# A change to a kernel

A Trainium2 kernel in Tile for eight cores. Each change is traced through the code before it is run; then its result is given, and at the end why.

## The inputs

From the reference program:

~~~python
kernel_name = 'mk_vit_tower_d1_tok_img256_4c2545'
~~~

The reference program's inputs, by name, type and shape, before any split over the cores:

~~~text
x: bfloat16 [16, 3, 512, 512]
L0_tok_W: bfloat16 [256, 768]
L0_tok_b: bfloat16 [256]
L0_attn_w_qkv: bfloat16 [256, 768]
L0_attn_w_out: bfloat16 [256, 256]
L0_attn_b_out: bfloat16 [256]
L0_attn_kan_a: bfloat16 [256]
L0_attn_kan_b: bfloat16 [256]
L0_ffn_sW1: bfloat16 [256, 256]
L0_ffn_sb1: bfloat16 [256]
L0_ffn_sW2: bfloat16 [256, 128]
L0_ffn_sb2: bfloat16 [128]
L0_ffn_sW3: bfloat16 [128, 256]
L0_ffn_sb3: bfloat16 [256]
L0_ffn_eW1: bfloat16 [4, 256, 128]
L0_ffn_eb1: bfloat16 [4, 128]
L0_ffn_eW2: bfloat16 [4, 128, 64]
L0_ffn_eb2: bfloat16 [4, 64]
L0_ffn_eW3: bfloat16 [4, 64, 256]
L0_ffn_eb3: bfloat16 [4, 256]
L0_ffn_gW: bfloat16 [256, 4]
L0_ffn_gb: bfloat16 [4]
~~~

## The kernel

This version passes the check below. Lines that stand in the diff are not repeated here, as marked.

~~~python
# ... lines 1 to 3 stand in the diff
from concourse import bass, mybir
F32 = mybir.dt.float32
BF16 = mybir.dt.bfloat16
F16 = mybir.dt.float16
I16 = mybir.dt.int16
ACTF = mybir.ActivationFunctionType
ALU = mybir.AluOpType
AX = mybir.AxisListType
PSUM = bass.MemoryType.PSUM
NTOK = 1024
# ... lines 14 to 58 stand in the diff
        ident[p, 1, 128 + p] = 1.0
    sel = np.zeros((5, 2, 128), np.float32)
    for e in range(4):
        sel[e, e // 2, (e % 2) * 64:(e % 2) * 64 + 64] = 1.0
    mag = np.full((1, 2, 128), 3072.0, np.float32)
    for p in range(128):
        if (p // 32) % 2 == 0:
# ... lines 66 to 82 stand in the diff
        t = {}
        shapes = dict(ru=F16, rv=F16, rr=BF16, mask=F32, rep=BF16, ident=BF16, sel=BF16, mag=F16)
        for n, d in shapes.items():
            a = cs[n]
            t[n] = C.tile(list(a.shape), d, name="c_" + n)
            nc.gpsimd.dma_start(out=t[n][:], in_=nc.inline_tensor(a, name="tab_" + n)[:, :])
        self.t = t
        self.id3 = t["ident"][:].rearrange("p (t f) -> p t f", t=2)
        self.ones256 = C.tile([128, 128], BF16, name="ones256")
        nc.vector.memset(self.ones256[:], 1.0 / 256.0)
        self.ones32 = C.tile([128, 32], BF16, name="ones32")
        nc.vector.memset(self.ones32[:], 1.0)
        self.onesr = C.tile([1, 128], BF16, name="onesr")
        nc.vector.memset(self.onesr[:], 1.0)
        self.row4096 = C.tile([1, 512], F16, name="row4096")
        nc.vector.memset(self.row4096[:], 4096.0)
        self.epst = C.tile([128, 1], F32, name="epst")
        nc.vector.memset(self.epst[:], EPS)
        self.lncs = C.tile([128, 1], F32, name="lncs")
        nc.vector.memset(self.lncs[:], float(np.log(CSC / WSC)))
        def vec(name, pat, shape, **kw):
            b = C.tile(shape, BF16, name="b_" + name)
            nc.gpsimd.dma_start(out=b[:], in_=pat)
            f = C.tile(shape, F32, name="f_" + name)
            nc.gpsimd.tensor_copy(f[:], b[:])
            return f
        with nc.allow_non_contiguous_dma("small bias vectors"):
            self.tokb = vec("tokb", ins["L0_tok_b"][:].rearrange("(t p) -> p t", p=128), [128, 2])
            self.bout = vec("bout", ins["L0_attn_b_out"][:].rearrange("(t p) -> p t", p=128), [128, 2])
            self.sb1 = vec("sb1", ins["L0_ffn_sb1"][:].rearrange("(t p) -> p t", p=128), [128, 2])
            self.sb2 = vec("sb2", ins["L0_ffn_sb2"][:].rearrange("(t p) -> p t", p=128), [128, 1])
            self.eb1 = vec("eb1", ins["L0_ffn_eb1"][:, :].rearrange("e p -> p e"), [128, 4])
            self.eb2 = vec("eb2", ins["L0_ffn_eb2"][:, :].rearrange("(r e) f -> (e f) r", e=2), [128, 2])
        self.wt = C.tile([128, 16, 2, 128], BF16, name="wt")
        with self.tc.sbuf_pool(name="wtmp", bufs=1) as W:
            wn = W.tile([128, 2, 768], BF16, name="wn")
            nc.sync.dma_start(out=wn[:], in_=ins["L0_tok_W"][:, :].rearrange("(t p) k -> p t k", p=128))
            w2 = W.tile([128, 2, 16, 128], BF16, name="w2")
            nc.gpsimd.memset(w2[:], 0.0)
            for et in range(2):
                src = wn[:, et, :].rearrange("p (r x) -> p x r", x=16)
                nc.vector.tensor_copy(w2[:, et, :, 0:48], src)
                nc.gpsimd.tensor_copy(w2[:, et, :, 64:112], src)
            idn = self.id3[:, 0, 0:128]
            for q in range(4):
                ps = self.pd()
                pb = ps[:].bitcast(BF16).rearrange("p (x t f) -> p x t f", x=4, t=2)
                for x in range(4):
                    for et in range(2):
                        nc.tensor.transpose(pb[:, x, et, :], w2[:, et, 4 * q + x, :], idn)
                nc.vector.tensor_copy(self.wt[:, 4 * q:4 * q + 4, :, :], pb)
            wq = W.tile([128, 2, 768], BF16, name="wq")
            nc.sync.dma_start(out=wq[:], in_=ins["L0_attn_w_qkv"][:, :].rearrange("(t p) k -> p t k", p=128))
            self.wqd = C.tile([128, 2, 4, 2, 2, 32], F16, name="wqd")
            self.wkd = C.tile([128, 2, 4, 2, 2, 32], F16, name="wkd")
            self.wk = C.tile([128, 2, 256], F16, name="wk")
            self.wv = C.tile([128, 2, 256], F16, name="wv")
            for et in range(2):
                nc.vector.tensor_scalar_mul(self.wk[:, et, :], wq[:, et, 256:512], WSC)
                nc.vector.tensor_scalar_mul(self.wv[:, et, :], wq[:, et, 512:768], WSC)
                for m in range(2):
                    for dst, off in ((self.wqd, 0), (self.wkd, 256)):
                        nc.vector.tensor_scalar_mul(
                            dst[:, et, :, :, m, :].rearrange("p h j d -> p (h j) d"),
                            wq[:, et, off:off + 256].rearrange("p (h d) -> p h d", d=32), WSC)
        def wload(name, pat, shape):
            b = C.tile(shape, BF16, name="w_" + name)
            nc.gpsimd.dma_start(out=b[:], in_=pat)
            return b
        self.wo = wload("wo", ins["L0_attn_w_out"][:, :].rearrange("(t p) k -> p t k", p=128), [128, 2, 256])
        self.sw1 = wload("sw1", ins["L0_ffn_sW1"][:, :].rearrange("(t p) k -> p t k", p=128), [128, 2, 256])
        self.sw2 = wload("sw2", ins["L0_ffn_sW2"][:, :].rearrange("(t p) k -> p t k", p=128), [128, 2, 128])
        self.sw3 = wload("sw3", ins["L0_ffn_sW3"][:, :], [128, 256])
        self.ew1 = C.tile([128, 4, 2, 128], BF16, name="ew1")
        self.ew2 = C.tile([128, 4, 64], BF16, name="ew2")
        self.ew3 = C.tile([128, 2, 256], BF16, name="ew3")
        for e in range(4):
            nc.gpsimd.dma_start(out=self.ew1[:, e, :, :], in_=ins["L0_ffn_eW1"][e, :, :].rearrange("(t p) k -> p t k", p=128))
            nc.gpsimd.dma_start(out=self.ew2[:, e, :], in_=ins["L0_ffn_eW2"][e, :, :])
            nc.gpsimd.dma_start(out=self.ew3[64 * (e % 2):64 * (e % 2) + 64, e // 2, :], in_=ins["L0_ffn_eW3"][e, :, :])
        self.gw = wload("gw", ins["L0_ffn_gW"][:, :].rearrange("(t p) k -> p t k", p=128), [128, 2, 4])
        self.gb = wload("gb", ins["L0_ffn_gb"][:].rearrange("(o k) -> o k", o=1), [1, 4])
        self.b3 = C.tile([5, 256], BF16, name="b3")
        nc.gpsimd.dma_start(out=self.b3[0:4, :], in_=ins["L0_ffn_eb3"][:, :])
        nc.gpsimd.dma_start(out=self.b3[4:5, :], in_=ins["L0_ffn_sb3"][:].rearrange("(o k) -> o k", o=1))
        self.kan_weights()
# ... lines 169 to 187 stand in the diff
                        n = tA + tB + tC
                        x = 1 if n % 2 == 0 else 0
# ... lines 190 to 211 stand in the diff
        nc = self.nc
        xt = self.xt[b]
        for et in range(2):
            ps = [self.pd(), self.pd()]
            for px in range(16):
                for half in range(2):
                    r = slice(64 * half, 64 * half + 48)
                    nc.tensor.matmul(ps[half][:].rearrange("p (n w) -> p n w", n=16),
# ... lines 220 to 277 stand in the diff
                kt = 2 * p2 + i
# ... lines 279 to 290 stand in the diff
                hp = 2 * hp2 + i
                o = pc[:, CW * i:CW * i + CW]
                for et in range(2):
# ... lines 294 to 467 stand in the diff
                ts_ = slice(128 * n, 128 * n + 128)
                o = ps[:, 256 * i:256 * i + 256]
                nc.tensor.matmul(o, lhsT=s2[:, ts_], rhs=self.sw3[:], start=True, stop=False)
# ... lines 471 to 522 stand in the diff
        tc, nc = self.tc, self.nc
        grp = [list(range(8))]
# ... lines 525 to 531 stand in the diff
                eng = nc.sync if r % 2 == 0 else nc.scalar
                eng.dma_start(out=self.out[2 * r + b, :, :].rearrange("(n p) e -> p n e", p=128),
                              in_=every[r, :, :].rearrange("p (n e) -> p n e", n=8))
def body(tc, ins, out, dev=False):
    K(tc, ins, out, dev).run()
def kernel(tc, ins, outs):
    body(tc, ins, outs[0])
~~~

## The check

Each version is built for the chip and then run in the instruction-level simulator with its race detector on. The run must end, and the outputs must be finite and agree with the reference within bounds. A version can fail by a data race, a semaphore race, a deadlock, NaN or inf, wrong values, a read of memory that it has not written, or a refusal by the build. The simulator fills memory that was never written with NaN and refuses most reads of bytes that still belong to an earlier tile. Tile gives a tile its slot at its first write; tiles of one tag take their slots in the order in which the code first writes them, while other ready work may be reordered; a deadlock over slots is found when the kernel is built.

## Change 1, to the kernel above

~~~diff
--- before.py
+++ after.py
@@ -1,3 +1,5 @@
+import itertools
+from collections import deque
 import numpy as np
 import ml_dtypes
 import concourse.tile as tile
@@ -14,45 +16,41 @@
 CW = 512
 CSC = 65536.0 / (4.0 * np.pi)
 WSC = 16.0
-MR = 1.5 * 2.0**23 * 1024.0
+MR = 1.5 * 2.0**23 * 2048.0
 SINSC = float(2.0 * np.pi / 65536.0 * (1.0 - 1e-6))
 PSC = 32.0 ** -0.5
 EPS = 1e-5
 def input_shard_spec():
     return {"x": (("core_a", "core_b", "hbm"), None, None, None)}
 def _consts():
-    ru = np.zeros((128, 128), np.float32)
-    rv = np.zeros((128, 2, 64), np.float32)
+    ru = np.zeros((128, 2, 128), np.float32)
+    rv = np.zeros((128, 64), np.float32)
     for j in range(4):
         for g in range(8):
-            for u in range(16):
-                tA, i = divmod(u, 8)
-                c = g * 16 + u
-                ru[32 * j + g, c] = 33.0
-                ru[32 * j + 8 + g, c] = 33.0 + 64.0 * i
-            for v in range(16):
-                tB, bq = divmod(v, 8)
-                c = (g % 4) * 16 + v
-                rv[32 * j + g, g // 4, c] = 2.0 + 4.0 * bq
-                rv[32 * j + 8 + g, g // 4, c] = 2.0 + 4.0 * bq
+            for u in range(32):
+                c = (g % 4) * 32 + u
+                ru[32 * j + g, g // 4, c] = 17.0
+                ru[32 * j + 8 + g, g // 4, c] = 17.0 + 32.0 * (u % 16)
+            for v in range(8):
+                c = g * 8 + v
+                rv[32 * j + g, c] = 2.0 + 4.0 * (v % 4)
+                rv[32 * j + 8 + g, c] = 2.0 + 4.0 * (v % 4)
         for c in range(128):
-            ru[32 * j + 16, c] = 3076.0 if (c % 16) < 8 else 3072.0
+            ru[32 * j + 16, :, c] = 3076.0 if (c % 32) < 16 else 3072.0
         for c in range(64):
-            rv[32 * j + 16, :, c] = 3076.0 if (c % 16) < 8 else 3072.0
-    rr = np.zeros((128, 2, 2, 32), np.float32)
+            rv[32 * j + 16, c] = 3076.0 if (c % 8) < 4 else 3072.0
+    rr = np.zeros((128, 2, 32), np.float32)
     for p in range(128):
-        sp, g4 = p // 64, (p % 64) // 16
         for s in range(2):
-            for i in range(2):
-                rr[p, s, i, 8 * (2 * s + sp) + 4 * i + g4] = 1.0
-    mask = np.zeros((128, 4, 16), np.float32)
+            rr[p, s, 16 * s + p // 8] = 1.0
+    mask = np.zeros((128, 4, 8), np.float32)
     for p in range(128):
-        mask[p, (p // 16) % 4, :] = 1.0
-    rep = np.zeros((8, 2, 128), np.float32)
-    for i in range(8):
+        mask[p, p // 32, :] = 1.0
+    rep = np.zeros((16, 2, 128), np.float32)
+    for i in range(16):
         for t in range(2):
-            for g in range(8):
-                rep[i, t, g * 16 + t * 8 + i] = 1.0
+            for g in range(4):
+                rep[i, t, g * 32 + t * 16 + i] = 1.0
     ident = np.zeros((128, 2, 256), np.float32)
     for p in range(128):
         ident[p, 0, p] = 1.0
@@ -66,17 +64,22 @@
             mag[0, 1, p] = 3076.0
     h = np.float16
     bf = ml_dtypes.bfloat16
-    return dict(ru=ru.astype(h), rv=rv.reshape(128, 128).astype(h), rr=rr.reshape(128, 128).astype(bf),
-                mask=mask.reshape(128, 64).astype(np.float32), rep=rep.reshape(8, 256).astype(bf),
-                ident=ident.reshape(128, 512).astype(bf), sel=sel.reshape(5, 256).astype(bf),
-                mag=mag.reshape(1, 256).astype(h))
+    return dict(ident=ident.reshape(128, 512).astype(bf), mag=mag.reshape(1, 256).astype(h),
+                ru=ru.reshape(128, 256).astype(h), rv=rv.astype(h), rr=rr.reshape(128, 64).astype(bf),
+                mask=mask.reshape(128, 32).astype(np.float32), rep=rep.reshape(16, 256).astype(bf),
+                sel=sel.reshape(5, 256).astype(bf))
 class K:
     def __init__(self, tc, ins, out, dev):
         self.tc, self.nc, self.ins, self.out, self.dev = tc, tc.nc, ins, out, dev
+        self.lag = deque()
     def pa(self):
         return self.psa.tile([128, 1024], F32, name="pa")
     def pd(self):
         return self.psd.tile([128, 512], F32, name="pd")
+    def pump(self, n=1):
+        for _ in range(n):
+            if self.lag:
+                self.lag.popleft()()
     def setup(self):
         nc, ins, C = self.nc, self.ins, self.const
         cs = _consts()
@@ -169,19 +172,19 @@
     def kan_weights(self):
         nc, ins, C = self.nc, self.ins, self.const
         with self.tc.sbuf_pool(name="ktmp", bufs=1) as W:
-            ab = W.tile([8, 2, 16, 2], BF16, name="ab")
+            ab = W.tile([16, 2, 8, 2], BF16, name="ab")
             for n, k in enumerate(("L0_attn_kan_a", "L0_attn_kan_b")):
-                nc.sync.dma_start(out=ab[:, n, :, :].rearrange("p q r -> p (q r)"),
-                                  in_=ins[k][:].rearrange("(i w) -> i w", i=8))
-            fr = W.tile([8, 2, 2, 16], F32, name="fr")
+                nc.gpsimd.dma_start(out=ab[:, n, :, :].rearrange("p q r -> p (q r)"),
+                                    in_=ins[k][:].rearrange("(i w) -> i w", i=16))
+            fr = W.tile([16, 2, 2, 8], F32, name="fr")
             nc.vector.tensor_tensor(fr[:, 0, :, :], ab[:, :, :, 1], ab[:, :, :, 0], ALU.add)
             nc.vector.tensor_tensor(fr[:, 1, :, :], ab[:, :, :, 1], ab[:, :, :, 0], ALU.subtract)
-            fq = W.tile([8, 2, 2, 2, 8], F32, name="fq")
-            for b in range(8):
-                hi, lo = fr[:, :, :, 8 + b], fr[:, :, :, 7 - b]
+            fq = W.tile([16, 2, 2, 2, 4], F32, name="fq")
+            for b in range(4):
+                hi, lo = fr[:, :, :, 4 + b], fr[:, :, :, 3 - b]
                 nc.vector.tensor_tensor(fq[:, :, 0, :, b], hi, lo, ALU.add)
                 nc.vector.tensor_tensor(fq[:, :, 1, :, b], hi, lo, ALU.subtract)
-            gc = W.tile([8, 2, 2, 2, 8], BF16, name="gc")
+            gc = W.tile([16, 2, 2, 2, 4], BF16, name="gc")
             for tA in range(2):
                 for tC in range(2):
                     for tB in range(2):
@@ -190,22 +193,22 @@
                         nc.vector.tensor_scalar_mul(gc[:, tA, tC, tB, :], fq[:, tC, tB, x, :], 1.0 if n < 2 else -1.0)
             ps = self.pd()
             for tA in range(2):
-                nc.tensor.matmul(ps[:, 0:32], lhsT=self.t["rep"][:, 128 * tA:128 * tA + 128],
+                nc.tensor.matmul(ps[:, 0:16], lhsT=self.t["rep"][:, 128 * tA:128 * tA + 128],
                                  rhs=gc[:, tA, :, :, :].rearrange("p c b q -> p (c b q)"),
                                  start=(tA == 0), stop=(tA == 1))
-            self.wT = C.tile([128, 2, 64], BF16, name="wT")
+            self.wT = C.tile([128, 2, 32], BF16, name="wT")
             mk = self.t["mask"][:].rearrange("p (g v) -> p g v", g=4)
             for m in range(2):
-                src = ps[:, 16 * m:16 * m + 16].rearrange("p (o v) -> p o v", o=1).to_broadcast([128, 4, 16])
+                src = ps[:, 8 * m:8 * m + 8].rearrange("p (o v) -> p o v", o=1).to_broadcast([128, 4, 8])
                 nc.vector.tensor_tensor(self.wT[:, m, :].rearrange("p (g v) -> p g v", g=4), mk, src, ALU.mult)
     def load_x(self, b):
         nc = self.nc
-        xt = self.xp.tile([128, 16, 512], BF16, name="xt")
+        xt = self.big.tile([128, 16, 512], BF16, name="big")
         x = self.ins["x"]
         for half in range(2):
             for c in range(3):
                 src = x[b, c, 256 * half:256 * half + 256, :].rearrange("(n y) w -> y n w", y=16)
-                eng = nc.sync if (c % 2 == 0) else nc.scalar
+                eng = nc.scalar if (half == 1 and b == 0) else nc.sync
                 eng.dma_start(out=xt[64 * half + 16 * c:64 * half + 16 * c + 16, :, :], in_=src)
         self.xt[b] = xt
     def embed(self, b):
@@ -220,58 +223,88 @@
                                      lhsT=self.wt[r, px, et, :],
                                      rhs=xt[r, :, :].rearrange("p n (w x) -> p n w x", x=16)[:, :, :, px],
                                      start=(px == 0), stop=(px == 15))
+                if px % 4 == 3:
+                    yield
             for half in range(2):
                 sl = slice(CW * half, CW * half + CW)
                 nc.vector.tensor_scalar_add(self.h[b][:, et, sl], ps[half][:], self.tokb[:, et:et + 1])
-    def ln(self, b, c, bias, cdt):
+        yield
+    def ln(self, h, hb, n, bias, fast):
+        nc, wk = self.nc, self.work
+        nc.gpsimd.tensor_copy(hb, h)
+        yield
+        pm = self.pd()
+        for et in range(2):
+            nc.tensor.matmul(pm[:, 0:n], lhsT=self.ones256[:], rhs=hb[:, et, :], start=(et == 0), stop=(et == 1))
+        hc = wk.tile([128, 2, CW], F32, name="hc")
+        sq = wk.tile([128, 2, CW], BF16, name="sq")
+        for et in range(2):
+            nc.vector.tensor_tensor(hc[:, et, 0:n], h[:, et, :], pm[:, 0:n], ALU.subtract)
+            if fast:
+                nc.scalar.activation(sq[:, et, 0:n], hc[:, et, 0:n], ACTF.Square)
+            else:
+                nc.vector.tensor_tensor(sq[:, et, 0:n], hc[:, et, 0:n], hc[:, et, 0:n], ALU.mult)
+        for _ in range(3):
+            yield
+        pv = self.pd()
+        for et in range(2):
+            nc.tensor.matmul(pv[:, 0:n], lhsT=self.ones256[:], rhs=sq[:, et, 0:n], start=(et == 0), stop=(et == 1))
+        yield
+        lv = wk.tile([128, CW], F32, name="lv")
+        nc.scalar.activation(lv[:, 0:n], pv[:, 0:n], ACTF.Ln, bias=self.epst[:])
+        rs = wk.tile([128, CW], F32, name="rs")
+        if bias is None:
+            nc.scalar.activation(rs[:, 0:n], lv[:, 0:n], ACTF.Exp, scale=-0.5)
+        else:
+            nc.scalar.activation(rs[:, 0:n], lv[:, 0:n], ACTF.Exp, scale=-0.5, bias=bias[:])
+        yield
+        self.lnout = hc, rs
+    def ln1(self, b, c, fast):
         nc, wk = self.nc, self.work
         sl = slice(CW * c, CW * c + CW)
-        h = self.h[b][:, :, sl]
-        hb = self.hb[b][:, :, sl]
-        nc.gpsimd.tensor_copy(hb, h)
-        pm = self.pd()
+        hb = wk.tile([128, 2, CW], BF16, name="hb")
+        yield from self.ln(self.h[b][:, :, sl], hb[:], CW, self.lncs, fast)
+        hc, rs = self.lnout
+        xn = wk.tile([128, 2, CW], F16, name="xn", bufs=2)
         for et in range(2):
-            nc.tensor.matmul(pm[:], lhsT=self.ones256[:], rhs=self.hb[b][:, et, sl], start=(et == 0), stop=(et == 1))
-        hc = wk.tile([128, 2, CW], cdt, name="hc")
-        for et in range(2):
-            nc.vector.tensor_tensor(hc[:, et, :], self.h[b][:, et, sl], pm[:], ALU.subtract)
-        sq = wk.tile([128, 2, CW], BF16, name="sq")
-        nc.scalar.activation(sq[:], hc[:], ACTF.Square)
-        pv = self.pa()
-        for et in range(2):
-            nc.tensor.matmul(pv[:, 0:CW], lhsT=self.ones256[:], rhs=sq[:, et, :], start=(et == 0), stop=(et == 1))
-        lv = wk.tile([128, CW], F32, name="lv")
-        nc.scalar.activation(lv[:], pv[:, 0:CW], ACTF.Ln, bias=self.epst[:])
-        rs = wk.tile([128, CW], F32, name="rs")
-        if bias is None:
-            nc.scalar.activation(rs[:], lv[:], ACTF.Exp, scale=-0.5)
-        else:
-            nc.scalar.activation(rs[:], lv[:], ACTF.Exp, scale=-0.5, bias=bias[:])
-        return hc, rs
-    def qkv(self, b, c):
+            nc.vector.tensor_tensor(xn[:, et, :], hc[:, et, :], rs[:], ALU.mult)
+        self.xn[b, c] = xn
+        yield
+    def kproj(self, b, c, fast):
         nc, wk = self.nc, self.work
         sl = slice(CW * c, CW * c + CW)
-        hc, rs = self.ln(b, c, self.lncs, F32)
-        xn = wk.tile([128, 2, CW], F16, name="xn")
-        for et in range(2):
-            nc.vector.tensor_tensor(xn[:, et, :], hc[:, et, :], rs[:], ALU.mult)
+        xn = self.xn[b, c]
+        engs = [nc.sync, nc.gpsimd, nc.scalar] if fast else [nc.sync]
+        n = 0
         for t in range(2):
             ps = self.pd()
             for et in range(2):
                 nc.tensor.matmul(ps[:], lhsT=self.wk[:, et, 128 * t:128 * t + 128], rhs=xn[:, et, :], start=(et == 0), stop=False)
             nc.tensor.matmul(ps[:], lhsT=self.t["mag"][:, 0:128], rhs=self.row4096[:], start=False, stop=True)
             y = ps[:].bitcast(I16).rearrange("p (n s) -> p n s", s=2)[:, :, 0]
-            hi = wk.tile([128, CW], F16, name="hi")
-            lo = wk.tile([128, CW], F16, name="lo")
+            hi = wk.tile([128, CW], F16, name="hi", bufs=2)
+            lo = wk.tile([128, CW], F16, name="lo", bufs=2)
             nc.vector.tensor_scalar(hi[:], y, MR, MR, ALU.add, ALU.subtract)
             nc.vector.tensor_tensor(lo[:], y, hi[:], ALU.subtract)
-            ys = self.ys[b][t]
-            for s in range(4):
-                for j in range(4):
-                    eng = nc.sync if (j % 2 == 0) else nc.gpsimd
-                    src = slice(32 * j + 8 * s, 32 * j + 8 * s + 8)
-                    eng.dma_start(out=ys[32 * j:32 * j + 8, s, sl], in_=hi[src, :])
-                    eng.dma_start(out=ys[32 * j + 8:32 * j + 16, s, sl], in_=lo[src, :])
+            ys = self.ys[t]
+            for hp in range(2):
+                for s in range(4):
+                    for j in (2 * hp, 2 * hp + 1):
+                        src = slice(32 * j + 8 * s, 32 * j + 8 * s + 8)
+                        for x, q in ((0, hi), (1, lo)):
+                            engs[n % len(engs)].dma_start(out=ys[32 * j + 8 * x:32 * j + 8 * x + 8, s, sl], in_=q[src, :])
+                            n += 1
+            yield
+    def qv(self, b, c, fast):
+        nc = self.nc
+        sl = slice(CW * c, CW * c + CW)
+        xn = self.xn[b, c]
+        for hp in range(4):
+            ps = self.pd()
+            for et in range(2):
+                nc.tensor.matmul(ps[:], lhsT=self.wqd[:, et, hp, :, :, :].rearrange("p j m d -> p (j m d)"), rhs=xn[:, et, :], start=(et == 0), stop=(et == 1))
+            nc.vector.tensor_scalar_mul(self.qT[b][:, hp, sl], ps[:], 1.0 / CSC)
+            yield
         for p2 in range(2):
             ps = self.pd()
             for i in range(2):
@@ -279,12 +312,12 @@
                 for et in range(2):
                     nc.tensor.matmul(ps[:, 256 * i:256 * i + 256], lhsT=xn[:, et, 128 * kt:128 * kt + 128],
                                      rhs=self.wv[:, et, :], start=(et == 0), stop=(et == 1))
-            nc.scalar.mul(self.vt[b][:, 4 * c + 2 * p2:4 * c + 2 * p2 + 2, :], ps[:].rearrange("p (i f) -> p i f", i=2), 1.0 / CSC)
-        for hp in range(4):
-            ps = self.pd()
-            for et in range(2):
-                nc.tensor.matmul(ps[:], lhsT=self.wqd[:, et, hp, :, :, :].rearrange("p j m d -> p (j m d)"), rhs=xn[:, et, :], start=(et == 0), stop=(et == 1))
-            nc.vector.tensor_scalar_mul(self.qT[b][:, hp, sl], ps[:], 1.0 / CSC)
+            nc.vector.tensor_scalar_mul(self.vt[b][:, 4 * c + 2 * p2:4 * c + 2 * p2 + 2, :], ps[:].rearrange("p (i f) -> p i f", i=2), 1.0 / CSC)
+            yield
+    def mc(self, b, c):
+        nc = self.nc
+        sl = slice(CW * c, CW * c + CW)
+        xn = self.xn[b, c]
         for hp2 in range(2):
             pc = self.pa()
             for i in range(2):
@@ -294,174 +327,224 @@
                     nc.tensor.matmul(o, lhsT=self.wkd[:, et, hp, :, :, :].rearrange("p j m d -> p (j m d)"), rhs=xn[:, et, :], start=(et == 0), stop=False)
                 nc.tensor.matmul(o, lhsT=self.t["mag"][:, 128:256], rhs=self.row4096[:], start=False, stop=True)
             y = pc[:].bitcast(I16).rearrange("p (h n s) -> p h n s", h=2, s=2)[:, :, :, 0]
-            nc.scalar.activation(self.mc[b][:, 2 * hp2:2 * hp2 + 2, sl], y, ACTF.Sin, scale=SINSC)
-    def kan(self, b, hp, c):
+            nc.scalar.activation(self.kT[b][:, 2 * hp2:2 * hp2 + 2, sl], y, ACTF.Sin, scale=SINSC)
+            self.pump()
+            yield
+    def sin_tile(self, pp, name, bufs):
+        o = self.uvp.tile([128, 2, CW], BF16, name=name, bufs=bufs)
+        y = pp[:].bitcast(I16).rearrange("p (h n s) -> p h n s", h=2, s=2)[:, :, :, 0]
+        self.nc.scalar.activation(o[:], y, ACTF.Sin, scale=SINSC)
+        return o
+    def kan(self, b):
         nc = self.nc
-        t, j0 = hp // 2, 2 * (hp % 2)
-        sl = slice(CW * c, CW * c + CW)
-        ys = self.ys[b][t]
-        rv = self.t["rv"][:].rearrange("p (i f) -> p i f", i=2)
-        rr = self.t["rr"][:].rearrange("p (s i f) -> p s i f", s=2, i=2)
-        uv = {}
-        for s in range(2):
-            for kind in range(2):
-                pp = [self.pa(), self.pa()]
+        ru = self.t["ru"][:].rearrange("p (k f) -> p k f", k=2)
+        rv = self.t["rv"]
+        rr = self.t["rr"][:].rearrange("p (s f) -> p s f", s=2)
+        def T(P, st, g, jj, m):
+            v, u = st["v"], st["u"]
+            Tt = self.pd()
+            for sp in range(2):
                 for k in range(2):
+                    q = 64 * sp + 32 * k
+                    nc.tensor.matmul(Tt[q:q + 32, :], lhsT=self.wT[:, m, :], rhs=u[sp, k][:, jj, :],
+                                     start=True, stop=True, tile_position=(0, q))
+            z = self.zp.tile([128, CW], BF16, name="z")
+            nc.vector.tensor_tensor(z[:], Tt[:], v[:, jj, :], ALU.mult)
+            st["z", jj, m] = z
+        def R(blk, st, g, hp, sl):
+            if g == 0:
+                blk["P"] = self.pd()
+            P = blk["P"]
+            for jj in range(2):
+                for m in range(2):
+                    q = 32 * (2 * jj + m)
+                    nc.tensor.matmul(P[q:q + 32, :], lhsT=rr[:, g, :], rhs=st["z", jj, m][:],
+                                     start=(g == 0), stop=(g == 1), tile_position=(0, q), skip_group_check=True)
+            if g == 1:
+                nc.vector.tensor_tensor(self.kT[b][:, hp, sl], P[:], self.kT[b][:, hp, sl], ALU.mult)
+        for c in range(2):
+            sl = slice(CW * c, CW * c + CW)
+            for hp in range(4):
+                t, j0 = hp // 2, 2 * (hp % 2)
+                ys = self.ys[t]
+                blk = {}
+                for g in range(2):
+                    st = {"u": {}}
+                    for x in range(5):
+                        pp = self.pa()
+                        for jj in range(2):
+                            r = slice(32 * (j0 + jj), 32 * (j0 + jj) + 32)
+                            o = pp[:, CW * jj:CW * jj + CW]
+                            if x == 0:
+                                for sp in range(2):
+                                    nc.tensor.matmul(pp[64 * sp:64 * sp + 64, CW * jj:CW * jj + CW], lhsT=rv[r, :],
+                                                     rhs=ys[r, 2 * g + sp, sl], start=True, stop=True, tile_position=(r.start, 64 * sp))
+                            else:
+                                sp, k = divmod(x - 1, 2)
+                                nc.tensor.matmul(o, lhsT=ru[r, k, :], rhs=ys[r, 2 * g + sp, sl], start=True, stop=True,
+                                                 tile_position=(r.start, 0))
+                        if x == 0:
+                            st["v"] = self.sin_tile(pp, "vb", 3)
+                        else:
+                            st["u"][sp, k] = self.sin_tile(pp, "ub", 9)
+                        self.pump()
+                        yield
                     for jj in range(2):
-                        j = j0 + jj
-                        r = slice(32 * j, 32 * j + 32)
-                        if kind == 0:
-                            nc.tensor.matmul(pp[jj][:, CW * k:CW * k + CW], lhsT=self.t["ru"][r, :],
-                                             rhs=ys[r, 2 * s + k, sl], start=True, stop=True, tile_position=(32 * j, 0))
-                        else:
-                            for sp in range(2):
-                                nc.tensor.matmul(pp[jj][64 * sp:64 * sp + 64, CW * k:CW * k + CW], lhsT=rv[r, k, :],
-                                                 rhs=ys[r, 2 * s + sp, sl], start=True, stop=True, tile_position=(32 * j, 64 * sp))
-                for jj in range(2):
-                    o = self.uvp.tile([128, 2, CW], BF16, name="ub" if kind == 0 else "vb")
-                    y = pp[jj][:].bitcast(I16).rearrange("p (h n s) -> p h n s", h=2, s=2)[:, :, :, 0]
-                    nc.scalar.activation(o[:], y, ACTF.Sin, scale=SINSC)
-                    uv[s, jj, kind] = o
-        P = self.psp.tile([128, CW], F32, name="pp")
-        for s in range(2):
-            for jj in range(2):
-                u, v = uv[s, jj, 0], uv[s, jj, 1]
-                for i in range(2):
-                    for m in range(2):
-                        T = self.pd()
-                        r = slice(64 * i, 64 * i + 64)
-                        for sp in range(2):
-                            nc.tensor.matmul(T[64 * sp:64 * sp + 64, :], lhsT=self.wT[r, m, :], rhs=u[r, sp, :],
-                                             start=True, stop=True, tile_position=(64 * i, 64 * sp))
-                        z = self.zp.tile([128, CW], BF16, name="z")
-                        nc.vector.tensor_tensor(z[:], T[:], v[:, i, :], ALU.mult)
-                        q = 32 * (2 * jj + m)
-                        nc.tensor.matmul(P[q:q + 32, :], lhsT=rr[:, s, i, :], rhs=z[:],
-                                         start=(s == 0 and i == 0), stop=(s == 1 and i == 1), tile_position=(0, q),
-                                         skip_group_check=True)
-        nc.vector.tensor_tensor(self.kT[b][:, hp, sl], P[:], self.mc[b][:, hp, sl], ALU.mult)
-    def attn(self, b, t, qc):
+                        for m in range(2):
+                            self.lag.append(lambda st=st, g=g, jj=jj, m=m: T(None, st, g, jj, m))
+                    self.lag.append(lambda blk=blk, st=st, g=g, hp=hp, sl=sl: R(blk, st, g, hp, sl))
+    def attn(self, b):
         nc = self.nc
-        qs = slice(256 * qc, 256 * qc + 256)
-        av = self.psv.tile([128, 512], F32, name="av")
-        for kt in range(8):
-            ks = slice(128 * kt, 128 * kt + 128)
-            S = self.pa()
-            for hl in range(2):
-                for jj in range(2):
-                    r = slice(64 * jj, 64 * jj + 64)
-                    nc.tensor.matmul(S[:, 512 * jj + 256 * hl:512 * jj + 256 * hl + 256],
-                                     lhsT=self.kT[b][r, 2 * t + hl, ks], rhs=self.qT[b][r, 2 * t + hl, qs],
-                                     start=True, stop=True, tile_position=(64 * jj, 0))
-            p = self.ptp.tile([128, 2, 2, 256], BF16, name="pt")
-            nc.scalar.activation(p[:].rearrange("p j h q -> p (j h q)"), S[:], ACTF.Exp, scale=PSC)
+        def AV(blk, p, kt, t):
+            if kt == 0:
+                blk["av"] = self.pd()
+            av = blk["av"]
             for hl in range(2):
                 for jj in range(2):
                     j = 2 * hl + jj
                     h = 4 * t + j
-                    o = slice(32 * j, 32 * j + 32)
-                    nc.tensor.matmul(av[o, 0:256], lhsT=self.vt[b][:, kt, 32 * h:32 * h + 32], rhs=p[:, jj, hl, :],
+                    nc.tensor.matmul(av[32 * j:32 * j + 32, 0:256], lhsT=self.vt[b][:, kt, 32 * h:32 * h + 32], rhs=p[:, jj, hl, :],
                                      start=(kt == 0), stop=(kt == 7), tile_position=(0, 32 * j), skip_group_check=True)
             for hl in range(2):
                 for jj in range(2):
                     j = 2 * hl + jj
-                    o = slice(32 * j, 32 * j + 32)
-                    nc.tensor.matmul(av[o, 256:512], lhsT=self.ones32[:], rhs=p[:, jj, hl, :],
+                    nc.tensor.matmul(av[32 * j:32 * j + 32, 256:512], lhsT=self.ones32[:], rhs=p[:, jj, hl, :],
                                      start=False, stop=(kt == 7), tile_position=(0, 32 * j), skip_group_check=True)
-        wk = self.work
-        lg = wk.tile([128, 256], F32, name="lg")
-        nc.scalar.activation(lg[:], av[:, 256:512], ACTF.Ln)
-        rc = wk.tile([128, 256], F32, name="rc")
-        nc.scalar.activation(rc[:], lg[:], ACTF.Exp, scale=-1.0)
-        nc.vector.tensor_tensor(self.oT[b][:, t, qs], av[:, 0:256], rc[:], ALU.mult)
-    def ffn(self, b, c):
+            if kt == 7:
+                rc = self.work.tile([128, 256], F32, name="rc")
+                nc.vector.reciprocal(rc[:], av[:, 256:512])
+                nc.vector.tensor_tensor(self.oT[b][:, t, blk["qs"]], av[:, 0:256], rc[:], ALU.mult)
+        for qc in range(4):
+            qs = slice(256 * qc, 256 * qc + 256)
+            for t in range(2):
+                blk = {"qs": qs}
+                for kt in range(8):
+                    ks = slice(128 * kt, 128 * kt + 128)
+                    S = self.pa()
+                    for hl in range(2):
+                        for jj in range(2):
+                            r = slice(64 * jj, 64 * jj + 64)
+                            nc.tensor.matmul(S[:, 512 * jj + 256 * hl:512 * jj + 256 * hl + 256],
+                                             lhsT=self.kT[b][r, 2 * t + hl, ks], rhs=self.qT[b][r, 2 * t + hl, qs],
+                                             start=True, stop=True, tile_position=(64 * jj, 0))
+                    p = self.ptp.tile([128, 2, 2, 256], BF16, name="pt")
+                    nc.scalar.activation(p[:].rearrange("p j h q -> p (j h q)"), S[:], ACTF.Exp, scale=PSC)
+                    self.pump(2 if len(self.lag) > 1 else 1)
+                    self.lag.append(lambda blk=blk, p=p, kt=kt, t=t: AV(blk, p, kt, t))
+                    yield
+    def ffn(self, b, off, N, fast=False):
         nc, wk = self.nc, self.work
-        sl = slice(CW * c, CW * c + CW)
+        nt = N // 128
+        sl = slice(off, off + N)
+        h2 = wk.tile([128, 2, CW], F32, name="h2")
+        hb2 = wk.tile([128, 2, CW], BF16, name="hb2", bufs=2)
         for et in range(2):
             ps = self.pd()
             for t in range(2):
-                nc.tensor.matmul(ps[:], lhsT=self.wo[:, t, 128 * et:128 * et + 128], rhs=self.oT[b][:, t, sl], start=(t == 0), stop=(t == 1))
-            nc.vector.scalar_tensor_tensor(self.h[b][:, et, sl], ps[:], self.bout[:, et:et + 1], self.h[b][:, et, sl], ALU.add, ALU.add)
-        hc, rs = self.ln(b, c, None, F32)
-        xn = wk.tile([128, 2, CW], BF16, name="xn2")
+                nc.tensor.matmul(ps[:, 0:N], lhsT=self.wo[:, t, 128 * et:128 * et + 128], rhs=self.oT[b][:, t, sl], start=(t == 0), stop=(t == 1))
+            nc.vector.scalar_tensor_tensor(h2[:, et, 0:N], ps[:, 0:N], self.bout[:, et:et + 1], self.h[b][:, et, sl], ALU.add, ALU.add)
+        yield
+        yield from self.ln(h2[:, :, 0:N], hb2[:, :, 0:N], N, None, fast)
+        hc, rs = self.lnout
+        xn = wk.tile([128, 2, CW], BF16, name="xn2", bufs=2)
         for et in range(2):
-            nc.vector.tensor_tensor(xn[:, et, :], hc[:, et, :], rs[:], ALU.mult)
+            nc.vector.tensor_tensor(xn[:, et, 0:N], hc[:, et, 0:N], rs[:, 0:N], ALU.mult)
+        yield
+        yield
         pg = self.pd()
-        g3 = pg[:, 0:16].rearrange("p (n e) -> p n e", n=4)
-        for n in range(4):
+        g3 = pg[:, 0:4 * nt].rearrange("p (n e) -> p n e", n=nt)
+        for n in range(nt):
             for et in range(2):
                 nc.tensor.matmul(g3[:, n, :], lhsT=xn[:, et, 128 * n:128 * n + 128], rhs=self.gw[:, et, :], start=(et == 0), stop=False)
             nc.tensor.matmul(g3[:, n, :], lhsT=self.onesr[:], rhs=self.gb[:], start=False, stop=True)
+        yield
         V = nc.vector
         def small(name, shape, d=F32):
             return wk.tile(shape, d, name=name)
         def bc(a):
-            return a[:].rearrange("p (n o) -> p n o", o=1).to_broadcast([128, 4, 4])
-        mx = small("mx", [128, 4])
+            return a[:].rearrange("p (n o) -> p n o", o=1).to_broadcast([128, nt, 4])
+        mx = small("mx", [128, nt])
         V.tensor_reduce(mx[:], g3, AX.X, ALU.max)
-        ex = small("ex", [128, 4, 4])
+        ex = small("ex", [128, nt, 4])
         V.tensor_tensor(ex[:], g3, bc(mx), ALU.subtract)
+        yield
         nc.scalar.activation(ex[:], ex[:], ACTF.Exp)
-        sm = small("sm", [128, 4])
+        sm = small("sm", [128, nt])
         V.tensor_reduce(sm[:], ex[:], AX.X, ALU.add)
         V.reciprocal(sm[:], sm[:])
-        pr = small("pr", [128, 4, 4])
+        pr = small("pr", [128, nt, 4])
         V.tensor_tensor(pr[:], ex[:], bc(sm), ALU.mult)
-        cnt = small("cnt", [128, 4, 4])
+        cnt = small("cnt", [128, nt, 4])
         V.memset(cnt[:], 0.0)
-        cmpt = small("cmpt", [128, 4, 4])
+        cmpt = small("cmpt", [128, nt, 4])
         for e in range(4):
             pe = pr[:, :, e:e + 1]
             if e > 0:
-                V.tensor_tensor(cmpt[:, :, 0:e], pe.to_broadcast([128, 4, e]), pr[:, :, 0:e], ALU.is_gt)
+                V.tensor_tensor(cmpt[:, :, 0:e], pe.to_broadcast([128, nt, e]), pr[:, :, 0:e], ALU.is_gt)
             V.memset(cmpt[:, :, e:e + 1], 0.0)
             if e < 3:
-                V.tensor_tensor(cmpt[:, :, e + 1:4], pe.to_broadcast([128, 4, 3 - e]), pr[:, :, e + 1:4], ALU.is_ge)
+                V.tensor_tensor(cmpt[:, :, e + 1:4], pe.to_broadcast([128, nt, 3 - e]), pr[:, :, e + 1:4], ALU.is_ge)
             V.tensor_tensor(cnt[:], cnt[:], cmpt[:], ALU.add)
         V.tensor_scalar(cnt[:], cnt[:], 1.5, None, ALU.is_lt)
         V.tensor_reduce(mx[:], pr[:], AX.X, ALU.max)
         V.tensor_tensor(pr[:], pr[:], bc(mx), ALU.subtract)
+        yield
+        yield
         nc.scalar.activation(pr[:], pr[:], ACTF.Exp)
+        yield "PRE"
         V.tensor_tensor(pr[:], pr[:], cnt[:], ALU.mult)
         V.tensor_reduce(sm[:], pr[:], AX.X, ALU.add)
         V.reciprocal(sm[:], sm[:])
-        wt = small("wtt", [128, 4, 5], BF16)
+        wt = small("wtt", [128, nt, 5], BF16)
         V.memset(wt[:], 1.0)
         V.tensor_tensor(wt[:, :, 0:4], pr[:], bc(sm), ALU.mult)
+        yield
         pt = self.pd()
         ptb = pt[:].bitcast(BF16)
-        for n in range(4):
+        for n in range(nt):
             nc.tensor.transpose(ptb[0:5, 128 * n:128 * n + 128], wt[:, n, :], self.id3[:, 0, 0:128])
         wT = small("wTt", [5, CW], BF16)
-        V.tensor_copy(wT[:], ptb[0:5, 0:CW])
+        V.tensor_copy(wT[:, 0:N], ptb[0:5, 0:N])
+        yield
         s1 = wk.tile([128, 2, CW], BF16, name="s1")
         for q in range(2):
             ps = self.pd()
             for et in range(2):
-                nc.tensor.matmul(ps[:], lhsT=self.sw1[:, et, 128 * q:128 * q + 128], rhs=xn[:, et, :], start=(et == 0), stop=(et == 1))
-            V.tensor_scalar(s1[:, q, :], ps[:], self.sb1[:, q:q + 1], 0.0, ALU.add, ALU.max)
+                nc.tensor.matmul(ps[:, 0:N], lhsT=self.sw1[:, et, 128 * q:128 * q + 128], rhs=xn[:, et, 0:N], start=(et == 0), stop=(et == 1))
+            V.tensor_scalar(s1[:, q, 0:N], ps[:, 0:N], self.sb1[:, q:q + 1], 0.0, ALU.add, ALU.max)
+            yield
+        e1s = []
+        for e in range(4):
+            pe1 = self.pd()
+            for et in range(2):
+                nc.tensor.matmul(pe1[:, 0:N], lhsT=self.ew1[:, e, et, :], rhs=xn[:, et, 0:N], start=(et == 0), stop=(et == 1))
+            e1 = wk.tile([128, CW], BF16, name="e1", bufs=4)
+            if fast:
+                nc.scalar.activation(e1[:, 0:N], pe1[:, 0:N], ACTF.Relu, bias=self.eb1[:, e:e + 1])
+            else:
+                V.tensor_scalar(e1[:, 0:N], pe1[:, 0:N], self.eb1[:, e:e + 1], 0.0, ALU.add, ALU.max)
+            e1s.append(e1)
+            yield
         s2 = wk.tile([128, CW], BF16, name="s2")
         ps = self.pd()
         for q in range(2):
-            nc.tensor.matmul(ps[:], lhsT=self.sw2[:, q, :], rhs=s1[:, q, :], start=(q == 0), stop=(q == 1))
-        V.tensor_scalar(s2[:], ps[:], self.sb2[:, 0:1], 0.0, ALU.add, ALU.max)
+            nc.tensor.matmul(ps[:, 0:N], lhsT=self.sw2[:, q, :], rhs=s1[:, q, 0:N], start=(q == 0), stop=(q == 1))
+        V.tensor_scalar(s2[:, 0:N], ps[:, 0:N], self.sb2[:, 0:1], 0.0, ALU.add, ALU.max)
+        yield
         g2 = wk.tile([128, 2, CW], BF16, name="g2")
         for r in range(2):
-            pe2 = self.pa()
+            pe2 = self.pd()
             for q in range(2):
                 e = 2 * r + q
-                pe1 = self.pa()
-                for et in range(2):
-                    nc.tensor.matmul(pe1[:, 0:CW], lhsT=self.ew1[:, e, et, :], rhs=xn[:, et, :], start=(et == 0), stop=(et == 1))
-                e1 = wk.tile([128, CW], BF16, name="e1")
-                nc.scalar.activation(e1[:], pe1[:, 0:CW], ACTF.Relu, bias=self.eb1[:, e:e + 1])
-                nc.tensor.matmul(pe2[64 * q:64 * q + 64, 0:CW], lhsT=self.ew2[:, e, :], rhs=e1[:], start=True, stop=True, tile_position=(0, 64 * q))
+                nc.tensor.matmul(pe2[64 * q:64 * q + 64, 0:N], lhsT=self.ew2[:, e, :], rhs=e1s[e][:, 0:N], start=True, stop=True, tile_position=(0, 64 * q))
             e2 = wk.tile([128, CW], BF16, name="e2")
-            nc.scalar.activation(e2[:], pe2[:, 0:CW], ACTF.Relu, bias=self.eb2[:, r:r + 1])
+            V.tensor_scalar(e2[:, 0:N], pe2[:, 0:N], self.eb2[:, r:r + 1], 0.0, ALU.add, ALU.max)
             pw = self.pd()
-            nc.tensor.matmul(pw[:], lhsT=self.t["sel"][:, 128 * r:128 * r + 128], rhs=wT[:], start=True, stop=True)
-            V.tensor_tensor(g2[:, r, :], pw[:], e2[:], ALU.mult)
-        for n2 in range(2):
+            nc.tensor.matmul(pw[:, 0:N], lhsT=self.t["sel"][:, 128 * r:128 * r + 128], rhs=wT[:, 0:N], start=True, stop=True)
+            V.tensor_tensor(g2[:, r, 0:N], pw[:, 0:N], e2[:, 0:N], ALU.mult)
+            yield
+        yield
+        for n2 in range(nt // 2):
             ps = self.pd()
             for i in range(2):
                 n = 2 * n2 + i
@@ -471,52 +554,89 @@
                 for r in range(2):
                     nc.tensor.matmul(o, lhsT=g2[:, r, ts_], rhs=self.ew3[:, r, :], start=False, stop=False)
                 for et in range(2):
-                    nc.tensor.matmul(o, lhsT=self.hb[b][:, et, CW * c + 128 * n:CW * c + 128 * n + 128], rhs=self.id3[:, et, :], start=False, stop=False)
+                    nc.tensor.matmul(o, lhsT=hb2[:, et, ts_], rhs=self.id3[:, et, :], start=False, stop=False)
                 nc.tensor.matmul(o, lhsT=wT[:, ts_], rhs=self.b3[:], start=False, stop=True)
-            nc.scalar.copy(self.res[b][:, 4 * c + 2 * n2:4 * c + 2 * n2 + 2, :], ps[:].rearrange("p (i f) -> p i f", i=2))
+            r0 = off // 128 + 2 * n2
+            dst = self.res[b][:, r0:r0 + 2, :]
+            if fast:
+                nc.scalar.copy(dst, ps[:].rearrange("p (i f) -> p i f", i=2))
+            else:
+                V.tensor_copy(dst, ps[:].rearrange("p (i f) -> p i f", i=2))
+            yield
+    def drive(self, main, fillers, rate):
+        acc, n = 0.0, 0
+        pending = list(fillers)
+        for _ in main:
+            n += 1
+            acc += rate
+            while acc >= 1.0:
+                acc -= 1.0
+                for f in pending:
+                    if f[0] <= n:
+                        try:
+                            next(f[1])
+                        except StopIteration:
+                            pending.remove(f)
+                        break
+        for f in pending:
+            for _ in f[1]:
+                pass
+    def until(self, gen, mark):
+        for x in gen:
+            yield
+            if x == mark:
+                return
+    def flush(self):
+        while self.lag:
+            self.pump()
     def run(self):
         tc, nc = self.tc, self.nc
         P = lambda n, b: tc.sbuf_pool(name=n, bufs=b)
         Q = lambda n, b: tc.psum_pool(name=n, bufs=b)
-        with (P("const", 1) as self.const, P("pers", 1) as pers,
-              Q("psa", 2) as self.psa, Q("psd", 2) as self.psd, Q("psp", 1) as self.psp, Q("psv", 1) as self.psv):
-            self.xt = {}
-            mk = lambda n, s, d: [pers.tile(s, d, name=f"{n}{b}") for b in range(2)]
-            self.h = mk("h", [128, 2, NTOK], F32)
-            self.hb = mk("hb", [128, 2, NTOK], BF16)
-            self.qT = mk("qT", [128, 4, NTOK], BF16)
-            self.kT = mk("kT", [128, 4, NTOK], BF16)
-            self.mc = self.kT
-            self.vt = mk("vt", [128, 8, 256], BF16)
-            self.oT = mk("oT", [128, 2, NTOK], BF16)
-            self.res = mk("res", [128, 8, 256], BF16)
-            self.ys = [[pers.tile([128, 4, NTOK], F16, name=f"ys{b}{t}") for t in range(2)] for b in range(2)]
-            with P("xp", 2) as self.xp:
-                self.load_x(0)
-                self.setup()
-                self.load_x(1)
-                for b in range(2):
-                    for t in range(2):
-                        nc.gpsimd.memset(self.ys[b][t][:], 4096.0)
-                for b in range(2):
-                    self.embed(b)
-            with P("work", 1) as self.work:
-                for b in range(2):
-                    for c in range(2):
-                        self.qkv(b, c)
-                with P("uvpX", 6) as self.uvp, P("zp", 4) as self.zp, P("ptp", 3) as self.ptp:
-                    for b in range(2):
-                        for hp in range(4):
-                            for c in range(2):
-                                self.kan(b, hp, c)
-                        for qc in range(4):
-                            for t in range(2):
-                                self.attn(b, t, qc)
-                        for c in range(2):
-                            self.ffn(b, c)
+        with (P("const", 1) as self.const, P("pers", 1) as pers, P("big", 2) as self.big,
+              Q("psa", 2) as self.psa, Q("psd", 4) as self.psd):
+            self.xt, self.xn = {}, {}
+            t8 = lambda n: pers.tile([128, 4, NTOK], BF16, name=n)
+            self.h = [pers.tile([128, 2, NTOK], F32, name=f"h{b}") for b in range(2)]
+            self.vt = [pers.tile([128, 8, 256], BF16, name=f"vt{b}") for b in range(2)]
+            self.ys = [pers.tile([128, 4, NTOK], F16, name=f"ys{t}") for t in range(2)]
+            nc.scalar.preload_act_table_set("natural_log_exp_and_others") if hasattr(nc.scalar, "preload_act_table_set") else None
+            self.load_x(0)
+            self.setup()
+            self.load_x(1)
+            for t in range(2):
+                nc.gpsimd.memset(self.ys[t][:], 4096.0)
+            self.qT, self.kT = [t8("qT0"), None], [t8("kT0"), None]
+            with (P("work", 1) as self.work, P("uvp", 1) as self.uvp, P("zp", 8) as self.zp, P("ptp", 3) as self.ptp,
+                  tc.manual_schedule(engines={mybir.EngineType.PE, mybir.EngineType.Activation})):
+                run = lambda *gs: [None for g in gs for _ in g]
+                ch = itertools.chain
+                run(self.embed(0))
+                qk = self.big.tile([128, 16, 512], BF16, name="big")
+                qk = qk[:].rearrange("p (i h) (n) -> p i (h n)", i=2).rearrange("p i (h n) -> p i h n", h=4)
+                self.qT[1], self.kT[1] = qk[:, 0, :, :], qk[:, 1, :, :]
+                a, b = self.ln1(0, 0, True), self.ln1(0, 1, True)
+                run(a)
+                run(b)
+                run(self.kproj(0, 0, True), self.kproj(0, 1, False))
+                self.drive(ch(self.mc(0, 0), self.mc(0, 1), self.kan(0)),
+                           [(2, self.qv(0, 0, False)), (2, self.qv(0, 1, False)), (3, self.embed(1))], 0.5)
+                orr = self.big.tile([128, 16, 512], BF16, name="big")
+                orr = orr[:].rearrange("p (i h) (n) -> p i (h n)", i=4)
+                self.oT = [orr[:, i, :].rearrange("p (t n) -> p t n", t=2) for i in range(2)]
+                self.res = [orr[:, 2 + i, :].rearrange("p (n f) -> p n f", n=8) for i in range(2)]
+                f00 = self.ffn(0, 0, 512)
+                self.drive(self.attn(0),
+                           [(1, ch(self.ln1(1, 0, False), self.kproj(1, 0, False), self.qv(1, 0, False),
+                                   self.ln1(1, 1, False), self.kproj(1, 1, False), self.qv(1, 1, False))),
+                            (36, self.until(f00, "PRE"))], 0.8)
+                self.drive(ch(self.mc(1, 0), self.mc(1, 1), self.kan(1)), [(4, f00)], 0.5)
+                self.drive(self.attn(1), [(6, self.ffn(0, 512, 512)), (36, self.ffn(1, 0, 512))], 0.8)
+                self.flush()
+                run(self.ffn(1, 512, 512, True))
             if self.dev:
                 for b in range(2):
-                    nc.sync.dma_start(out=self.out[b, :, :].rearrange("(n p) e -> p n e", p=128), in_=self.res[b][:])
+                    nc.sync.dma_start(out=self.out[b, :, :].rearrange("(n p) e -> p n e", p=128), in_=self.res[b])
             else:
                 self.gather(pers)
     def gather(self, pers):
@@ -525,7 +645,7 @@
         for b in range(2):
             every = nc.dram_tensor(f"every{b}", [8, 128, 8 * 256], BF16)
             mine = nc.dram_tensor(f"mine{b}", [128, 8 * 256], BF16)
-            nc.sync.dma_start(out=mine[:, :], in_=self.res[b][:].rearrange("p n e -> p (n e)"))
+            nc.sync.dma_start(out=mine[:, :], in_=self.res[b].rearrange("p n e -> p (n e)"))
             from concourse.kernels.custom_comms.mesh import tile_mesh_allgather_device
             tile_mesh_allgather_device(tc, every[:, :, :], mine[:, :], replica_groups=grp)
             for r in range(8):
~~~

### Trace

1. The diff, in order.
- Imports `itertools` and `deque`.
- `MR` granularity goes from 1024 to 2048. `_consts` reshapes `ru` to [128,256], `rv` to [128,64], `rr` to [128,64], `mask` to [128,32] and `rep` to [16,256].
- `K` gains `lag` and `pump`.
- `kan_weights` splits the 256 coefficients as 16x16.
- `load_x` uses tag "big". `embed`, `ln`, `ln1`, `kproj`, `qv`, `mc`, `kan`, `attn` and `ffn` become generators. `ys` is shared between batches, and `kT` doubles as the Sin target.
- `drive`, `until` and `flush` interleave the generators. PSUM becomes psa 2 x 2 banks plus psd 4 x 1, under `manual_schedule` for PE and Activation.
- `gather` reads `self.res[b]` as a view.

2. Tables. Is the 16-way split consistent? Block i covers frequencies 16i..16i+15. The centre in half units is 17+32i, matching `17.0 + 32.0 * (u % 16)`. Offsets 4b+2 match `2.0 + 4.0 * (v % 4)`, and `hi, lo = fr[..., 4 + b], fr[..., 3 - b]` mirror around the centre. The hi part drops the 32i term: 2048·32 = 65536, zero modulo 2^16. Consistent.

3. Numeric range. lo is at most 1024 in size, exact in fp16. The worst sum is about 17·32768 + 497·1024 = 1.07M around 12.58M. It stays inside 2^23..2^24, so the low 16 bits remain the phase. The quarter turn is 4096·4 = 16384. The change of `MR` holds.

4. Row layout in `kan`. T writes row 64sp+32k+8g'+v, since `mask[p, p // 32, :]` picks column group g'. v holds row 64sp+8(4k+g')+v, the same row. `rr[p, s, 16 * s + p // 8]` gives 16s+8sp+4k+g', which is 8·slot+group, as before. In `kan_weights`, `ps[:, 0:16]` is 2·2·4, and `8 * m` picks tC. Shapes agree.

5. PE tiles. `pp` bank jj is written only by row tile `32*(j0+jj)`; the two sp writes use column tiles 0 and 64 of that row tile. Could different row tiles share a bank? The Trainium skill says two such writes collide. Each jj has its own 512-column bank, so it does not arise inside a tile; the next pa in that slot waits for the Sin read. T and R use row tile 0 and disjoint quadrants.

6. Accumulation bits. R sets start at g=0 once per quadrant q. AV starts each quadrant's numerator first; the denominator has `start=False`. The Trainium skill says a first matmul clears the whole bank on its quadrants, so columns 256:512 find clear bits and overwrite at kt=0. The j quadrants are independent.

7. Leftover lag. Each kan g pumps five and appends five, so `kan(0)` ends with T,T,T,T,R of hp=3, c=1. Could `attn(0)` read kT before that R? Step 1 pops two T, step 2 two T, step 3 R and AV0. hp=3 is first read with t=1 at step 9. Step 1 reads hp 0 and 1 only, whose R is already issued. Closed.

8. Slots ub, vb, z, pt.
- ub: four of g live while four of g+1 are made, 8 of 9. By g+2 all T of g have been issued.
- vb: 2 of 3. z: at most 8 of 8.
- pt: p0, p1, p2 are live at step 3; AV0 is issued at the end of step 3, before p3. Afterwards the lag holds one or two AV. No wait points forward in program order.

9. psd, four slots. During `kan(0)` the worst filler is `embed(1)`, holding two across yields. P holds one from R(g=0) to R(g=1), and T takes the fourth, freed by its own z multiply. At a new P the previous P is done. In `kan(1)`, f00 uses pe2 and pw together, with P: three. In attn, av plus pg or pv plus one more fits. psa has one or two live. PSUM is 4+4 = 8 banks. The count reaches four but not five.

10. Tag "big", two slots, four tiles: xt0, xt1, qk, orr. `embed(0)` finishes before the qk call, and `embed(1)` is drained by the first drive before the orr call. In `attn(0)`, oT is written near step 9, while qT[1] is written on the tenth filler call, near step 13, so orr gets its slot before qk. Does that reversal deadlock? Both xt tiles have all their readers earlier in the code, so both slots become free. All of kT[1], qT[1], oT and res is written before being read, including partitions 48..63 that xt leaves empty.

11. Fillers. xn has two slots: xn[0,*] is last used in the first drive and xn[1,*] is used until `mc(1,*)`. In the second drive the chain needs about 31 calls and finishes near step 39; `until(f00, "PRE")` then takes 15 calls of the remaining 20. It needs oT columns 0:512, whose last AV is issued at step 33, before the gate at 36. `until` leaves f00 open because f00 is still referenced, and the third drive finishes it. In the fourth drive `ffn(0,512)` runs before `ffn(1,0)`, with the remainder drained. `drive` advances one filler at a time, so hc, sq, lv and rs never have two live owners. `self.lnout` is set and read in the same `next`.

12. Shared `ys`: `kproj(1,*)` writes it after every `kan(0)` matmul that reads it has been issued; Tile orders the overwrite. Rows 16..31 keep 4096 from the memset, and rows 17..31 meet zero weights.

13. Views. qk becomes [128,2,4,1024], and orr four pieces of 2048 viewed as [2,1024] or [8,256]. Sizes match 16·512 = 8192. Parsing of `(n)` and the interface of `manual_schedule` are not shown.

14. SBUF, approximately: const 27 KiB, pers 56, big 32, work 45, uvp 24, zp 8, ptp 6, about 198 KiB against about 208 usable. The setup temporaries close before work opens.

15. Operand rules. The new `V.tensor_copy` and `reciprocal` read one PSUM tensor; GpSimd touches only SBUF (`hb` from `h`); `kproj` DMAs go SBUF to SBUF. Legal.

16. Weighing: no fault follows from the printed lines. The riskiest access is the psd load while `embed(1)` holds two banks beside P and T; T's own `nc.vector.tensor_tensor(z[:], Tt[:], ...)` returns its slot. The residual doubt is the build accepting the manual order. The forecast is a pass.

Verdict before the run: it passes the check (chance of passing: 77 in 100).

### Result

The version passed the check.

## Why change 1 passed

A near version deadlocked:

~~~text
concourse.bass_interp.DeadlockException: Deadlock detected!
Tile cnt_4457 (needed by I-4458, InstMemset from kernel.py::478) is waiting for a slot of tag 'cnt' (without tag= or offset=, a tile's tag is its name) of pool 'work' (bufs=1); all of that tag's slots are held by cnt_2837.
Tile cmpt_4459 (needed by I-4460, InstMemset from kernel.py::484) is waiting for a slot of tag 'cmpt' (without tag= or offset=, a tile's tag is its name) of pool 'work' (bufs=1); all of that tag's slots are held by cmpt_2839.
[cut]
~~~

From that version to this one:

~~~diff
--- before.py
+++ after.py
@@ -430,5 +430,5 @@
                     p = self.ptp.tile([128, 2, 2, 256], BF16, name="pt")
                     nc.scalar.activation(p[:].rearrange("p j h q -> p (j h q)"), S[:], ACTF.Exp, scale=PSC)
-                    self.pump()
+                    self.pump(2 if len(self.lag) > 1 else 1)
                     self.lag.append(lambda blk=blk, p=p, kt=kt, t=t: AV(blk, p, kt, t))
                     yield
~~~

The easiest place to break is the hand-over from `kan(0)` to `attn(0)`. `kan(0)` leaves five closures in `lag`: four T and one R. `manual_schedule` names PE, and `ptp` has three slots for `pt`.

`self.pump(2 if len(self.lag) > 1 else 1)` drains this backlog. Step 1 pops two T, step 2 two T, and step 3 pops R and AV0. AV0, the last reader of the first `pt`, is therefore issued before the fourth `pt` is written. From step 4 on, one AV is left over after each step.

With `self.pump()` each step pops one and appends one, so `lag` stays at five and AV0 comes only in step 6. The fourth Exp needs the slot that AV0 frees. On PE, the S of step 6 stands before AV0 and needs the psa slot that the fourth Exp must first read. That closes the cycle.

The printed message names only `cnt` and `cmpt`, held by earlier tiles of those tags. Their memsets have no inputs and run ahead on VectorE, while the holder's later readers sit behind the stall, so these are likely symptoms; the message is cut before any `pt` line. The rule is in the code: order on PE, two psa slots, three `pt` slots. Tile found the cycle while building, so nothing reached a chip.

The trace in hindsight. The forecast was right. Steps 7 and 8 decided it: the pops per step and "AV0 is issued at the end of step 3, before p3" recount correctly.

One count is false. Step 8 says "four of g live while four of g+1 are made, 8 of 9". The last T of g is pumped at x=3, before the fourth `ub` of g+1 is written at x=4, so seven are held in code order. Its bound for `z` is true but loose: T of g runs at x=0 to 3 and R reads at x=4, so four are held. Step 2 also names the block's frequencies one too low: a centre of 17+32i half units belongs to 16i+1..16i+16, while 16i..16i+15 are the coefficient indices; the tables themselves agree.

Step 16 named the psd load as the riskiest access; the near run points to `lag` against `ptp` instead. The run settles the doubts of step 13, the parsing of `(n)` and `manual_schedule`, whose definitions are not printed, and the rough space sum of step 14.

To carry over. When deferred work carries a backlog into a new loop under a fixed engine order, count how many steps pass before a tile's last reader is issued, and compare that with the tag's slots.
